# A change to a kernel

A Trainium2 kernel in Tile for eight cores. Each change is traced through the code before it is run; then its result is given, and at the end why.

## The inputs

From the reference program:

~~~python
kernel_name = 'mk_adaln_d1_jaxref_r4_297c4b'
~~~

The reference program's inputs, by name, type and shape, before any split over the cores:

~~~text
L0_attn_hidden_states: bfloat16 [2, 2048, 256]
L0_attn_ln_gamma: bfloat16 [256]
L0_attn_ln_beta: bfloat16 [256]
L0_attn_W_qkv: bfloat16 [768, 256]
L0_attn_b_qkv: bfloat16 [768]
L0_attn_W_out: bfloat16 [256, 256]
L0_attn_b_out: bfloat16 [256]
L0_ffn_gate_w: bfloat16 [8, 256]
L0_ffn_gate_b: bfloat16 [8]
L0_ffn_w1: bfloat16 [8, 256, 256]
L0_ffn_b1: bfloat16 [8, 256]
L0_ffn_w2: bfloat16 [8, 256, 256]
L0_ffn_b2: bfloat16 [8, 256]
L0_ffn_w3: bfloat16 [8, 256, 256]
L0_ffn_b3: bfloat16 [8, 256]
L0_c: bfloat16 [2, 256]
L0_wmod: bfloat16 [256, 1536]
~~~

## The kernel

This version passes the check below.

~~~python
import numpy as np
import concourse.bass as bass
import concourse.tile as tile
from concourse import mybir
from concourse.libnrt import (
    PhysicalAddress,
    get_dma_mask_from_physical,
    logical_to_physical_core_id,
)
from concourse.masks import make_identity
F32 = mybir.dt.float32
BF = mybir.dt.bfloat16
U32 = mybir.dt.uint32
ALU = mybir.AluOpType
ACTF = mybir.ActivationFunctionType
ET = mybir.EngineType
EPS = 1e-5
VW = 17
SLOT = 512 + 2 * 16 * VW
BLOCKS = [(0, 0, 128), (1, 0, 128), (2, 0, 128), (3, 0, 128)]
HALF, POS = (0, 1, 0, 1), (0, 0, 1, 1)
KEYS = [(0, 0), (0, 2), (0, 1), (1, 0), (1, 2), (0, 3), (2, 0), (2, 2), (3, 0), (3, 2)]
KEYS += [(d, t) for d in (1, 2, 3) for t in (1, 3)]
RATE = 0.75
def input_shard_spec():
    return {
        "L0_attn_hidden_states": ("core_a", ("core_b", "hbm"), None),
        "L0_c": ("core_a", None),
    }
def _phys(arm, r):
    chip = arm.logical - arm.logical % 8
    return logical_to_physical_core_id(chip + r, arm.node_id_4, trn_type="TRN2")
def _engines(mask, n, taken=0):
    mine = [e for e in range(16) if (mask & ~taken) >> e & 1][:n]
    assert len(mine) == n
    return sum(1 << e for e in mine)
def kernel(tc, ins, outs):
    nc = tc.nc
    V, S, P, T = nc.vector, nc.scalar, nc.gpsimd, nc.tensor
    g = lambda n: ins["L0_" + n]
    x_d, c_d, wmod_d = g("attn_hidden_states"), g("c"), g("wmod")
    out_d = outs[0]
    nb = len(BLOCKS)
    with (
        tc.sbuf_pool(name="sb", bufs=1) as sb,
        tc.sbuf_pool(name="wk", bufs=2) as wk,
        tc.psum_pool(name="ps", bufs=1) as ps,
    ):
        rot = [6, 7]
        def bank(k, shape, dt=F32, name="bk"):
            return ps.tile(shape, dt, offset=2048 * k, name=name)
        def otile(shape, dt=F32):
            rot.append(rot.pop(0))
            return bank(rot[-1], shape, dt, "o")
        res = sb.tile([128, 4, 256], BF, name="res")
        gbuf = sb.tile([128, 4, 8, 256], BF, name="gbuf")
        rslow = sb.tile([128, 4, 256], BF, name="rslow")
        gslow = sb.tile([128, 4, 8, 256], BF, name="gslow")
        rall = sb.tile([128, 4, 17], F32, name="rall")
        flag = sb.tile([128, 2], BF, name="flag")
        gflag = sb.tile([128, 8, 2], BF, name="gflag")
        ok = sb.tile([1, 1], mybir.dt.int32, name="ok")
        cc = sb.tile([128, 2], BF, name="cc")
        nc.scalar.dma_start(out=cc[:], in_=c_d[0].rearrange("(c p) -> p c", p=128))
        xt = sb.tile([128, 4, 256], BF, name="xt")
        xv = x_d[0].rearrange("(t p) f -> p t f", p=128)
        nc.sync.dma_start(out=xt[:, 0:2], in_=xv[:, 0:2])
        wm = sb.tile([128, 2, 512], BF, name="wm")
        wm2 = sb.tile([128, 2, 1024], BF, name="wm2")
        wmv = wmod_d[:, :].rearrange("(c p) n -> p c n", p=128)
        nc.sync.dma_start(out=wm[:], in_=wmv[:, :, 0:512])
        wqkv = sb.tile([128, 6, 256], BF, name="wqkv")
        wqv = g("attn_W_qkv")[:, :].rearrange("(n p) f -> p n f", p=128)
        nc.sync.dma_start(out=wqkv[:, 0:4], in_=wqv[:, 0:4])
        pcol = sb.tile([128, 10], BF, name="pcol")
        nc.sync.dma_start(out=pcol[:, 0:2], in_=g("attn_ln_gamma")[:].rearrange("(c p) -> p c", p=128))
        nc.sync.dma_start(out=xt[:, 2:4], in_=xv[:, 2:4])
        nc.sync.dma_start(out=wqkv[:, 4:6], in_=wqv[:, 4:6])
        nc.sync.dma_start(out=pcol[:, 2:4], in_=g("attn_ln_beta")[:].rearrange("(c p) -> p c", p=128))
        nc.sync.dma_start(out=pcol[:, 4:10], in_=g("attn_b_qkv")[:].rearrange("(c p) -> p c", p=128))
        tab = np.zeros((128, 14), np.float32)
        par = (np.arange(128) // 16) % 2
        tab[:, 0] = 0.25 * (par == 0)
        tab[:, 1] = 0.25 * (par == 1)
        tab[:, 2:10] = np.arange(8)
        for r in range(4):
            tab[32 * r : 32 * r + 32, 10 + r] = 1.0
        tab_d = nc.inline_tensor(tab)
        ct = sb.tile([128, 14], F32, name="ct")
        nc.sync.dma_start(ct[:], tab_d[:])
        nc.sync.dma_start(out=wm2[:], in_=wmv[:, :, 512:1536])
        wo = sb.tile([128, 2, 256], BF, name="wo")
        nc.sync.dma_start(out=wo[:], in_=g("attn_W_out")[:, :].rearrange("(n p) f -> p n f", p=128))
        rows = sb.tile([24, 256], BF, name="rows")
        nc.sync.dma_start(out=rows[0:8, :], in_=g("ffn_gate_w")[:, :])
        nc.sync.dma_start(out=rows[8:16, :], in_=g("ffn_b1")[:, :])
        nc.sync.dma_start(out=rows[16:24, :], in_=g("ffn_b2")[:, :])
        bo = sb.tile([128, 256], BF, name="bo")
        nc.sync.dma_start(out=bo[:], in_=g("attn_b_out")[:].partition_broadcast(128))
        gateb = sb.tile([128, 8], BF, name="gateb")
        nc.sync.dma_start(out=gateb[:], in_=g("ffn_gate_b")[:].partition_broadcast(128))
        b3 = sb.tile([8, 256], BF, name="b3")
        nc.sync.dma_start(out=b3[:], in_=g("ffn_b3")[:, :])
        w1 = sb.tile([128, 8, 2, 256], BF, name="w1")
        w2 = sb.tile([128, 8, 2, 256], BF, name="w2")
        w3 = sb.tile([128, 8, 2, 256], BF, name="w3")
        order = tc.manual_schedule(engines={ET.PE, ET.Activation, ET.DVE, ET.Pool})
        order.__enter__()
        warm = sb.tile([128, 1], F32, name="warm")
        V.memset(warm[:], 0.0)
        S.activation(warm[:], warm[:], ACTF.Exp)
        negsel = sb.tile([128, 16], F32, name="negsel")
        nhalf = sb.tile([128, 4], F32, name="nhalf")
        V.memset(nhalf[:], -0.5)
        idb = sb.tile([128, 128], BF, name="idb")
        make_identity(nc, idb[:])
        kvs = [[sb.tile([128, SLOT], BF, name=f"kv{d}{x}") for x in "ab"] for d in range(4)]
        def vslot(t):
            return t[:, 512:SLOT].rearrange("p (t h e) -> p t h e", t=2, h=16)
        for x in range(2):
            P.memset(vslot(kvs[0][x])[:, :, :, 16:17], 1.0)
        idf = sb.tile([128, 128], F32, name="idf")
        make_identity(nc, idf[:])
        def rstd(dst, var, sl=slice(0, 128)):
            n = dst.shape[1]
            P.tensor_scalar(dst, var, EPS, None, op0=ALU.add)
            P.tensor_tensor(dst, dst, nhalf[sl, 0:n], op=ALU.pow)
        mv = sb.tile([128, 4, 2], F32, name="mv")
        rs = sb.tile([128, 4], F32, name="rs")
        def ln_stats(dst_mv, src):
            st = wk.tile([128, 6], F32, name="st", bufs=4)
            V.bn_stats(out=st[:], in_=src)
            V.bn_aggr(out=dst_mv, in_=st[:])
        def xhat(t, dst):
            nm = sb.tile([128, 1], F32, name=f"nm{t}")
            P.tensor_scalar(nm[:], mv[:, t, 0:1], rs[:, t : t + 1], -1.0, op0=ALU.mult, op1=ALU.mult)
            S.activation(dst, xt[:, t, :], ACTF.Identity, bias=nm[:], scale=rs[:, t : t + 1])
        ln_stats(mv[:, 0, :], xt[:, 0, :])
        rstd(rs[:, 0:1], mv[:, 0:1, 1])
        ex = sb.tile([128, 2], F32, name="ex")
        S.activation(ex[:], cc[:], ACTF.Exp, scale=-1.0)
        V.tensor_scalar(ex[:], ex[:], 1.0, None, op0=ALU.add)
        V.reciprocal(ex[:], ex[:])
        sbc = sb.tile([128, 2, 2, 128], BF, name="sbc")
        V.tensor_tensor(sbc[:, 0], ex[:].unsqueeze(2).to_broadcast([128, 2, 128]),
                        cc[:].unsqueeze(2).to_broadcast([128, 2, 128]), op=ALU.mult)
        shi = sbc[:, 0, :, 0]
        ln_stats(mv[:, 1, :], xt[:, 1, :])
        rstd(rs[:, 1:2], mv[:, 1:2, 1])
        sa = sb.tile([128, 256], F32, name="sa")
        c1 = sb.tile([128, 256], F32, name="c1")
        pms = [bank(6, [128, 256], name="pm"), bank(7, [128, 256], name="pm")]
        for half in (1, 0):
            for k in range(2):
                T.matmul(pms[half][:], lhsT=sbc[:, 0, k, :], rhs=wm[:, k, half * 256 : half * 256 + 256], start=k == 0, stop=k == 1)
        V.tensor_scalar(c1[:], pms[1][:], 1.0, None, op0=ALU.add)
        S.copy(sa[:], pms[0][:])
        n1 = sb.tile([128, 256], F32, name="n1")
        wT = sb.tile([128, 2, 768], BF, name="wT")
        wTr = sb.tile([128, 2, 512], BF, name="wTr")
        pw = [bank(c, [128, 768], BF, "pw") for c in range(2)]
        for ns in ((0, 1, 2, 3), (4, 5)):
            for c in range(2):
                for n in ns:
                    T.transpose(pw[c][:, n * 128 : n * 128 + 128], wqkv[:, n, c * 128 : c * 128 + 128], idb[:])
        colsa = sb.tile([128, 10], F32, name="colsa")
        def weights():
            V.tensor_copy(colsa[:, 0:2], pcol[:, 0:2])
            for c in range(2):
                S.activation(wT[:, c, :], pw[c][:], ACTF.Copy, scale=colsa[:, c : c + 1])
        def raw():
            V.tensor_copy(colsa[:, 2:10], pcol[:, 2:10])
            for c in range(2):
                S.copy(wTr[:, c, 0:256], pw[c][:, 0:256])
        h = sb.tile([128, 4, 256], F32, name="h")
        ys = sb.tile([128, 4, 256], BF, name="ys")
        xnT = sb.tile([128, 2, 4, 128], BF, name="xnT")
        qp = sb.tile([128, 2, 4, 2, 128], BF, name="qp")
        qz = [sb.tile([128, 4, 2, 2, 128], BF, name=f"qz{t}") for t in range(4)]
        bqc = sb.tile([128, 2], F32, name="bqc")
        mv2s, rs2s = {}, {}
        tmps = {}
        def stats_a(t):
            tmps[t] = tmp = wk.tile([128, 256], F32, name="tmp")
            V.scalar_tensor_tensor(tmp[:], xt[:, t, :], mv[:, t, 0:1], c1[:], op0=ALU.subtract, op1=ALU.mult)
        def stats(t):
            V.scalar_tensor_tensor(h[:, t, :], tmps[t][:], rs[:, t : t + 1], sa[:], op0=ALU.mult, op1=ALU.add)
        def stats2(t):
            mv2s[t] = mv2 = wk.tile([128, 2], F32, name="mv2", bufs=4)
            rs2s[t] = rs2 = wk.tile([128, 1], F32, name="rs2", bufs=4)
            ln_stats(mv2[:], h[:, t, :])
            V.tensor_scalar(rs2[:], mv2[:, 1:2], EPS, None, op0=ALU.add)
            P.tensor_tensor(rs2[:], rs2[:], nhalf[:, 0:1], op=ALU.pow)
        def norm2(t):
            V.tensor_scalar(ys[:, t, :], h[:, t, :], mv2s[t][:, 0:1], rs2s[t][:], op0=ALU.subtract, op1=ALU.mult)
        turned = {}
        def turn(t):
            turned[t] = pt = bank(2 if t == 0 else 7, [128, 256], BF, "pt")
            for c in range(2):
                T.transpose(pt[:, c * 128 : c * 128 + 128], ys[:, t, c * 128 : c * 128 + 128], idb[:])
        def x_evac(t):
            V.tensor_copy(xnT[:, :, t, :], turned[t][:].rearrange("p (c q) -> p c q", c=2))
        def q_mm(t, pq):
            for n in range(2):
                for c in range(2):
                    T.matmul(pq[:, n * 128 : n * 128 + 128], lhsT=wT[:, c, n * 128 : n * 128 + 128],
                             rhs=xnT[:, c, t, :], start=c == 0, stop=c == 1)
        def q_evac(t, pq):
            for n in range(2):
                V.scalar_tensor_tensor(
                    qp[:, n, t], pq[:, n * 128 : n * 128 + 128].unsqueeze(1).to_broadcast([128, 2, 128]),
                    bqc[:, n : n + 1], ct[:, 0:2].unsqueeze(2).to_broadcast([128, 2, 128]),
                    op0=ALU.add, op1=ALU.mult)
        pkvs = {}
        def proj(t):
            if t == 0:
                pkvs["q"] = pq = bank(4, [128, 256], name="pq")
                q_mm(0, pq[:])
            if t == 0:
                pk, pv = bank(3, [128, 256], name="pk")[:], bank(5, [128, 256], name="pv")[:]
            else:
                pkv = bank((0, 5, 6, 6)[t], [128, 512], name="pkv")
                pk, pv = pkv[:, 0:256], pkv[:, 256:512]
            pkvs[t] = pk, pv
            for n in range(2):
                for c in range(2):
                    T.matmul(pk[:, n * 128 : n * 128 + 128], lhsT=wT[:, c, 256 + n * 128 : 384 + n * 128],
                             rhs=xnT[:, c, t, :], start=c == 0, stop=c == 1)
            for c in range(2):
                T.matmul(pv, lhsT=xnT[:, c, t, :], rhs=wT[:, c, 512:768], start=c == 0, stop=c == 1)
        def k_evac(t):
            (S.copy if t == 0 else V.tensor_copy)(kvs[0][HALF[t]][:, 0:512].rearrange("p (n q) -> p n q", n=2)[:, :, POS[t] * 128 : POS[t] * 128 + 128],
                          pkvs[t][0].rearrange("p (n q) -> p n q", n=2))
        def v_evac(t):
            (S.copy if t < 1 else V.tensor_copy)(
                vslot(kvs[0][HALF[t]])[:, POS[t], :, 0:16], pkvs[t][1].rearrange("p (h d) -> p h d", h=16))
        cctx = tc.collective(replica_groups=[list(range(8))], shared_outs=[k[:] for ks in kvs[1:] for k in ks] + [gbuf[:], gslow[:], gflag[:]], sems=9 + nb)
        cx = cctx.__enter__()
        def send(x):
            for arm in tc.SwitchCoreId([ET.Pool]):
                me = arm.logical % 8
                taken = 0
                for d in range(1, 4):
                    ph = _phys(arm, me ^ d)
                    m = _engines(get_dma_mask_from_physical(arm.pa.phys, ph), 5, taken)
                    taken |= m
                    pa = PhysicalAddress.from_phys(ph)
                    cx.remote_dma_fused([bass.RemoteDMATransfer(
                        dma_engine_mask=m, srcs=[kvs[0][x][:]],
                        dsts=[bass.Dst(kvs[d][x][:], rid=pa.rid, pnc=pa.pnc, write_sem=cx.sems[3 * x + d - 1].sem)])])
            for d in range(3):
                cx.wait_inc(cx.sems[3 * x + d], 5, acquire=[kvs[d + 1][x][:]])
        def slot(kt):
            d, t = KEYS[kt]
            return kvs[d][HALF[t]][:]
        def kpos(kt):
            return POS[KEYS[kt][1]]
        def kslot(n, kt):
            o = n * 256 + kpos(kt) * 128
            return slot(kt)[:, o : o + 128]
        cols = sb.tile([128, 2, 24], F32, name="cols")
        ga = sb.tile([128, 256], F32, name="ga")
        gb = sb.tile([128, 256], F32, name="gb")
        gbb = sb.tile([128, 256], BF, name="gbb")
        modc = sb.tile([128, 4], F32, name="modc")
        woT = sb.tile([128, 2, 256], BF, name="woT")
        boe = sb.tile([128, 256], F32, name="boe")
        base = sb.tile([128, 4, 256], F32, name="base")
        wtmp = sb.tile([128, 4, 2, 2, 32], BF, name="wtmp")
        ind = sb.tile([8, 8, 128], BF, name="ind")
        ones = sb.tile([128, 128], BF, name="ones")
        def setup():
            for w, nm in ((w1, "ffn_w1"), (w2, "ffn_w2"), (w3, "ffn_w3")):
                P.tensor_copy(w[0:1, 0, 0, 0:1], kvs[1][1][0:1, 0:1])
                nc.sync.dma_start(out=w[:], in_=g(nm)[:, :, :].rearrange("e (c p) o -> p e c o", p=128))
            sf = sb.tile([128, 2], F32, name="sf")
            V.tensor_tensor(sf[:], ex[:], cc[:], op=ALU.mult)
            V.tensor_tensor(sbc[:, 1], sf[:].unsqueeze(2).to_broadcast([128, 2, 128]), sbc[:, 0], op=ALU.subtract)
            for t in range(4):
                if t:
                    pq = otile([128, 256])
                    q_mm(t, pq[:])
                    q_evac(t, pq[:])
                    yield 0.8, -9
                for r in range(4):
                    V.tensor_scalar(qz[t][:, r], qp[:, :, t], ct[:, 10 + r : 11 + r], None, op0=ALU.mult)
                spread.add(t)
                yield 0.8, -9
            pm2 = otile([128, 2, 256])
            for i, off in enumerate((0, 768)):
                for k in range(4):
                    T.matmul(pm2[:, i], lhsT=sbc[:, k // 2, k % 2, :], rhs=wm2[:, k % 2, off : off + 256], start=k == 0, stop=k == 3)
            src = wk.tile([128, 2, 256], F32, name="gsrc", bufs=1)
            V.tensor_copy(src[:], pm2[:])
            sg = wk.tile([128, 2, 256], F32, name="sg", bufs=1)
            V.tensor_scalar(sg[:], src[:], 0.0, 2.0, op0=ALU.is_ge, op1=ALU.mult)
            V.tensor_scalar(sg[:], sg[:], -1.0, None, op0=ALU.add)
            V.scalar_tensor_tensor(src[:], src[:], -1.0, src[:], op0=ALU.mult, op1=ALU.max)
            for i, dst in enumerate((ga, gb)):
                V.scalar_tensor_tensor(dst[:], src[:, i], 0.25, sg[:, i], op0=ALU.max, op1=ALU.mult)
            yield 1.2, 0.3
            pv = otile([128, 2, 256], BF)
            for c in range(2):
                for n in range(2):
                    T.transpose(pv[:, c, n * 128 : n * 128 + 128], wqkv[:, 4 + n, c * 128 : c * 128 + 128], idb[:])
            V.tensor_copy(wTr[:, :, 256:512], pv[:])
            yield 1.2, 0.3
            woN = sb.tile([128, 2, 256], BF, name="woN")
            pw = otile([128, 2, 256], BF)
            for c in range(2):
                for n in range(2):
                    T.transpose(pw[:, c, n * 128 : n * 128 + 128], wo[:, n, c * 128 : c * 128 + 128], idb[:])
            V.tensor_copy(woN[:], pw[:])
            for i in range(4):
                V.tensor_copy(wtmp[:, i], wo[:, i % 2, :].rearrange("o (t r e) -> o r t e", t=2, r=4)[:, 2 * (i // 2) : 2 * (i // 2) + 2])
            yield 1.2, 0.3
            pbv = otile([128, 2])
            for n in range(2):
                for c in range(2):
                    T.matmul(pbv[:, n : n + 1], lhsT=wTr[:, c, 256 + n * 128 : 384 + n * 128], rhs=pcol[:, 2 + c : 3 + c],
                             start=c == 0, stop=c == 1)
            bvc = sb.tile([128, 2], F32, name="bvc")
            V.tensor_tensor(bvc[:], pbv[:], colsa[:, 8:10], op=ALU.add)
            bvb = sb.tile([128, 2, 128], BF, name="bvb")
            V.tensor_copy(bvb[:], bvc[:].unsqueeze(2).to_broadcast([128, 2, 128]))
            yield 0.6, -9
            pb = otile([128, 256])
            for c in range(2):
                T.matmul(pb[:], lhsT=bvb[:, c, :], rhs=woN[:, c, :], start=c == 0, stop=c == 1)
            V.tensor_tensor(boe[:], pb[:], bo[:], op=ALU.add)
            for t in range(4):
                P.tensor_tensor(base[:, t, :], h[:, t, :], boe[:], op=ALU.add)
                P.tensor_tensor(base[:, t, :], base[:, t, :], ga[:], op=ALU.mult)
                P.tensor_tensor(base[:, t, :], base[:, t, :], xt[:, t, :], op=ALU.add)
            yield 0.6, -9
            pw = otile([128, 2, 256], BF)
            for c in range(2):
                for n in range(2):
                    T.transpose(pw[:, c, n * 128 : n * 128 + 128], wtmp[:, 2 * c + n].rearrange("p a b c -> p (a b c)"), idb[:])
            V.tensor_tensor(woT[:], pw[:], ga[:].unsqueeze(1).to_broadcast([128, 2, 256]), op=ALU.mult)
            yield 0.6, -9
            pt = otile([128, 2, 24], BF)
            for c in range(2):
                T.transpose(pt[:, c, :], rows[:, c * 128 : c * 128 + 128], idb[0:24, 0:24])
            V.tensor_copy(cols[:], pt[:])
            yield 0.6, -9
            pc = otile([128, 4])
            for j in range(4):
                off = 256 + 128 * j
                for k in range(2):
                    T.matmul(pc[:, j : j + 1], lhsT=wm2[:, k, off : off + 128], rhs=shi[:, k : k + 1], start=k == 0, stop=k == 1)
            V.tensor_copy(modc[:, 0:2], pc[:, 0:2])
            V.tensor_scalar(modc[:, 2:4], pc[:, 2:4], 1.0, None, op0=ALU.add)
            V.tensor_copy(gbb[:], gb[:])
            V.tensor_copy(ind[:], idb[0:8, 0:8].unsqueeze(2).to_broadcast([8, 8, 128]))
            V.memset(ones[:], 1.0)
            V.tensor_tensor(b3[:], b3[:], gbb[0:8], op=ALU.mult)
            yield 0.6, -9
            for e in range(8):
                V.tensor_tensor(w3[:, e], w3[:, e], gbb[:].unsqueeze(1).to_broadcast([128, 2, 256]), op=ALU.mult)
                yield 0.6, -9
        sent = []
        def flush_out(b):
            blk, p0, nq = BLOCKS[b]
            od = out_d[:, :, :].rearrange("a (r b p) f -> b p (a r) f", r=4, p=128)
            nc.sync.dma_start(out=od[blk][p0 : p0 + nq], in_=gbuf[p0 : p0 + nq, blk])
        tail = []
        def finish(b):
            if slow:
                return
            blk, p0, nq = BLOCKS[b]
            sl = slice(p0, p0 + nq)
            if b == nb - 1:
                for k in range(2):
                    hs = slice(64 * k, 64 * k + 64)
                    inc = cx.remote_dma_broadcast_einops(
                        gbuf[hs, blk], res[hs, blk, :], remote_sem=cx.sems[(6 + b, 8 + nb)[k]], repeat="R p f -> S p R f")
                    cx.wait_inc(cx.sems[(6 + b, 8 + nb)[k]], inc, acquire=[gbuf[hs, blk]])
                flush_out(b - 1)
                return
            sent.append(cx.remote_dma_broadcast_einops(
                gbuf[sl, blk], res[sl, blk, :], remote_sem=cx.sems[6 + b], repeat="R p f -> S p R f"))
            if b:
                flush_out(b - 1)
            cx.wait_inc(cx.sems[6 + b], sent[b], acquire=[gbuf[sl, blk]])
        slow = []
        gated = set()
        def guard():
            cl = wk.tile([128, 68], F32, name="cl", bufs=1)
            flat = rall[:].rearrange("p a b -> p (a b)")
            c2 = wk.tile([128, 68], F32, name="c2", bufs=1)
            P.tensor_scalar(cl[:], flat, 1e-33, None, op0=ALU.is_ge)
            P.tensor_scalar(c2[:], flat, 1e30, None, op0=ALU.is_le)
            P.tensor_tensor(c2[:], cl[:], c2[:], op=ALU.mult)
            return c2
        def guard2(c2):
            V.tensor_reduce(flag[:, 0:1], c2[:], axis=mybir.AxisListType.X, op=ALU.min)
            P.tensor_copy(flag[:, 1:2], flag[:, 0:1])
            fsent = cx.remote_dma_broadcast_einops(
                gflag[:], flag[:], remote_sem=cx.sems[6 + nb], repeat="R p f -> S p R f")
            cx.wait_inc(cx.sems[6 + nb], fsent, acquire=[gflag[:]])
        def verdict():
            pf = otile([1, 16])
            T.matmul(pf[:], lhsT=ones[:, 0:1], rhs=gflag[:].rearrange("p a b -> p (a b)"), start=True, stop=True)
            return pf
        def verdict2(pf):
            okf = wk.tile([1, 1], F32, name="okf", bufs=1)
            V.tensor_reduce(okf[:], pf[:], axis=mybir.AxisListType.X, op=ALU.min)
            V.tensor_scalar(ok[:], okf[:], 127.5, None, op0=ALU.is_ge)
        def redo():
            slow.append(True)
            V.tensor_scalar(negsel[:], idb[:, 0:16], -1.0, None, op0=ALU.mult)
            V.tensor_tensor(negsel[:], negsel[:], idb[:, 16:32], op=ALU.subtract)
            nonlocal ctx
            for b, (t, p0, nq) in enumerate(BLOCKS):
                ctx = bank(5, [128, 512], name="ctx")
                V.memset(ctx[:], 0.0)
                sl = slice(p0, p0 + nq)
                m = wk.tile([128, 16], F32, name="rowmax")
                part = wk.tile([128, 8], F32, name="part")
                for hd in range(16):
                    n, r, par_ = hd // 8, hd % 8 // 2, hd % 2
                    for s in range(8):
                        sp = bank(s % 4, [128, 256], name="smax")
                        T.matmul(sp[sl], lhsT=qz[t][:, r, n, par_, sl], rhs=kvs[s // 2][s % 2][:, n * 256 : n * 256 + 256],
                                 start=True, stop=True)
                        V.tensor_reduce(part[sl, s : s + 1], sp[sl], axis=mybir.AxisListType.X, op=ALU.max)
                    V.tensor_reduce(m[sl, hd : hd + 1], part[sl], axis=mybir.AxisListType.X, op=ALU.max)
                mp = wk.tile([128, 128], BF, name="mparts")
                V.memset(mp[:], 0.0)
                V.tensor_copy(mp[sl, 0:16], m[sl])
                V.tensor_tensor(m[sl], m[sl], mp[sl, 0:16], op=ALU.subtract)
                V.tensor_copy(mp[sl, 16:32], m[sl])
                mt = otile([128, 128], BF)
                T.transpose(mt[:], mp[:], idb[:])
                mz = wm2[:].rearrange("p a (b c) -> p (a b) c", c=128)
                for hd in range(16):
                    V.tensor_scalar(mz[:, hd, 0:nq], mt[:, sl], negsel[:, hd : hd + 1], None, op0=ALU.mult)
                for kt in range(16):
                    pts = []
                    for r in range(4):
                        sp = bank(r, [128, 4 * nq], name="sslow")
                        for n in range(2):
                            T.matmul(sp[:, n * 2 * nq : (n + 1) * 2 * nq].rearrange("p (a q) -> p a q", a=2),
                                     lhsT=kslot(n, kt), rhs=qz[t][:, r, n, :, sl], start=True, stop=False)
                            T.matmul(sp[:, n * 2 * nq : (n + 1) * 2 * nq].rearrange("p (a q) -> p a q", a=2),
                                     lhsT=ones[:], rhs=mz[:, 8 * n + 2 * r : 8 * n + 2 * r + 2, 0:nq], start=False, stop=True)
                        pt = wk.tile([128, 1536], BF, name="pt", bufs=6)
                        S.activation(pt[:, 0 : 4 * nq], sp[:], ACTF.Exp)
                        pts.append(pt)
                    for r in range(4):
                        for ii in range(4):
                            hd = 8 * (ii // 2) + 2 * r + ii % 2
                            T.matmul(ctx[32 * ii : 32 * ii + VW, r * nq : r * nq + nq],
                                     lhsT=vslot(slot(kt))[:, kpos(kt), hd, :], rhs=pts[r][:, ii * nq : ii * nq + nq],
                                     start=kt == 0 and r == 0, stop=kt == 15, skip_group_check=True)
                for _ in post(b):
                    pass
                for _ in side.pop():
                    pass
            inc = 0
            for blk in range(4):
                inc += cx.remote_dma_broadcast_einops(
                    gslow[:, blk], rslow[:, blk, :], remote_sem=cx.sems[7 + nb], repeat="R p f -> S p R f")
            cx.wait_inc(cx.sems[7 + nb], inc, acquire=[gslow[:]])
            od = out_d[:, :, :].rearrange("a (r b p) f -> b p (a r) f", r=4, p=128)
            for blk in range(4):
                nc.sync.dma_start(out=od[blk], in_=gslow[:, blk])
        kept, early = [], []
        def keep(n):
            if tail and not slow:
                if not kept:
                    kept.append(bank(2, [128, 512], name="keep"))
                for _ in range(n):
                    T.matmul(kept[0][:], lhsT=idb[:], rhs=w1[:, 0].rearrange("p a b -> p (a b)"),
                             start=True, stop=True)
        def post(b):
            blk, p0, nq = BLOCKS[b]
            sl = slice(p0, p0 + nq)
            cT = early[0] if early and not slow else wk.tile([128, 4, 128], BF, name="cT")
            r0 = 2 if early and not slow else 0
            src = ctx[:, 0 : 4 * nq].rearrange("p (r q) -> p r q", r=4)
            V.tensor_copy(cT[:, r0:, 0:nq], src[:, r0:])
            keep(3)
            yield 0.6, 0.1
            tp = otile([128, 16, 32], BF)
            for r in range(4):
                T.transpose(tp[sl, 4 * r : 4 * r + 4, :].rearrange("p a b -> p (a b)"), cT[:, r, 0:nq], idb[:])
            rden = rall[:, blk, 0:16]
            V.reciprocal(rden[sl], tp[sl, :, 16])
            cn = wk.tile([128, 16, 16], BF, name="cn")
            V.tensor_tensor(cn[sl], tp[sl, :, 0:16], rden[sl].unsqueeze(2).to_broadcast([nq, 16, 16]), op=ALU.mult)
            keep(4)
            yield 0.6, 0.2
            tp2 = otile([128, 2, 128], BF)
            cnf = cn[sl].rearrange("p a b -> p (a b)")
            for c in range(2):
                T.transpose(tp2[:, c, 0:nq], cnf[:, c * 128 : c * 128 + 128], idb[sl, sl])
            cnT = wk.tile([128, 2, 128], BF, name="cnT")
            V.tensor_copy(cnT[:, :, 0:nq], tp2[:, :, 0:nq])
            keep(2)
            yield 0.2, 0.2
            ao = otile([128, 256])
            for c in range(2):
                T.matmul(ao[sl], lhsT=cnT[:, c, 0:nq], rhs=woT[:, c, :], start=c == 0, stop=c == 1)
            x1 = wk.tile([128, 256], F32, name="x1", bufs=4)
            V.tensor_tensor(x1[sl], ao[sl], base[sl, blk, :], op=ALU.add)
            mv = wk.tile([128, 2], F32, name="mvp")
            st = wk.tile([128, 6], F32, name="stp")
            V.bn_stats(out=st[sl], in_=x1[sl])
            V.bn_aggr(out=mv[sl], in_=st[sl])
            rs = rall[:, blk, 16:17]
            V.tensor_scalar(rs[sl], mv[sl, 1:2], EPS, None, op0=ALU.add)
            P.tensor_tensor(rs[sl], rs[sl], nhalf[sl, 0:1], op=ALU.pow)
            yield 0.9, 1.9
            keep(8)
            if b == nb - 1 and not slow:
                c2 = guard()
            z = wk.tile([128, 256], F32, name="z")
            V.tensor_scalar(z[sl], x1[sl], mv[sl, 0:1], rs[sl], op0=ALU.subtract, op1=ALU.mult)
            h2f = wk.tile([128, 2, 128], F32, name="h2f")
            h2 = wk.tile([128, 2, 128], BF, name="h2", bufs=4)
            zts = []
            for c in range(2):
                zt = otile([128, 128])
                T.transpose(zt[:, 0:nq], z[sl, c * 128 : c * 128 + 128], idf[sl, sl])
                if tail and not slow:
                    zts.append(zt)
                    if c:
                        S.activation(h2[:, 1, :], zt[:], ACTF.Identity, scale=modc[:, 3:4], bias=modc[:, 1:2])
                    else:
                        V.tensor_scalar(h2[:, 0, :], zt[:], modc[:, 2:3], modc[:, 0:1], op0=ALU.mult, op1=ALU.add)
                else:
                    V.tensor_scalar(h2f[:, c, 0:nq], zt[:, 0:nq], modc[:, 2 + c : 3 + c], modc[:, c : c + 1],
                                    op0=ALU.mult, op1=ALU.add)
            if zts:
                for c in range(2):
                    V.tensor_scalar(h2f[:, c, :], zts[c][:], modc[:, 2 + c : 3 + c], modc[:, c : c + 1],
                                    op0=ALU.mult, op1=ALU.add)
            else:
                V.tensor_copy(h2[:, :, 0:nq], h2f[:, :, 0:nq])
            cw = wk.tile([128, 8], F32, name="cw", bufs=4)
            cwT = wk.tile([8, 128], BF, name="cwT", bufs=4)
            def gate_a():
                lgp = otile([128, 8])
                for c in range(2):
                    T.matmul(lgp[sl], lhsT=h2f[:, c, 0:nq], rhs=cols[:, c, 0:8], start=c == 0, stop=c == 1)
                lg = wk.tile([128, 8], F32, name="lg")
                V.tensor_tensor(lg[sl], lgp[sl], gateb[sl], op=ALU.add)
                mx = wk.tile([128, 8], F32, name="mx")
                V.max(out=mx[sl], in_=lg[sl])
                ix = wk.tile([128, 8], U32, name="ix")
                V.max_index(out=ix[sl], in_max=mx[sl], in_values=lg[sl])
                ixf = wk.tile([128, 2], F32, name="ixf")
                V.tensor_copy(ixf[sl], ix[sl, 0:2])
                nm = wk.tile([128, 1], F32, name="nm")
                V.tensor_scalar(nm[sl], mx[sl, 0:1], -1.0, None, op0=ALU.mult)
                return lg, nm, ixf
            def gate_b(lg, nm, ixf):
                pe = wk.tile([128, 8], F32, name="pe")
                den = wk.tile([128, 1], F32, name="den")
                S.activation(pe[sl], lg[sl], ACTF.Exp, bias=nm[sl], accum_out=den[sl])
                return pe, den, ixf
            def gate2(pe, den, ixf):
                V.reciprocal(den[sl], den[sl])
                m2 = wk.tile([128, 8], F32, name="m2")
                P.tensor_scalar(cw[sl], ct[sl, 2:10], ixf[sl, 0:1], pe[sl, 0:1], op0=ALU.is_equal, op1=ALU.mult)
                P.tensor_scalar(m2[sl], ct[sl, 2:10], ixf[sl, 1:2], pe[sl, 1:2], op0=ALU.is_equal, op1=ALU.mult)
                cwb = wk.tile([128, 8], BF, name="cwb")
                P.tensor_tensor(cw[sl], cw[sl], m2[sl], op=ALU.add)
                P.tensor_scalar(cw[sl], cw[sl], den[sl], None, op0=ALU.mult)
                P.tensor_copy(cwb[sl], cw[sl])
                return cwb
            def bias3(cwb):
                cwp = otile([8, 128], BF)
                T.transpose(cwp[:, 0:nq], cwb[sl], idb[sl, sl])
                (S.copy if tail and not slow else V.tensor_copy)(cwT[:, 0:nq], cwp[:, 0:nq])
            if tail:
                side.append(ffn(b, h2, x1, cw, cwT))
            yield 1.2, 0.7
            ga_ = gate_a()
            if not tail:
                side.append(ffn(b, h2, x1, cw, cwT))
                ready[side[-1]] = max(clock["dve"], clock["t"] + 0.3) + 0.5
            yield 0.7, 0.5
            gt = gate_b(*ga_)
            yield 0.1, 0.6
            cwb = gate2(*gt)
            if b == nb - 1 and not slow:
                guard2(c2)
            yield 0.1, 1.0
            for _ in range(6 if tail and not slow else 0):
                yield 0, 0
            bias3(cwb)
            keep(2)
            gated.add((bool(slow), b))
            yield 0.2, 0
        def ffn(b, h2, x1, cw, cwT):
            blk, p0, nq = BLOCKS[b]
            sl = slice(p0, p0 + nq)
            acc = wk.tile([128, 256], F32, name="acc", bufs=2)
            ep = 256 // nq
            count = [0]
            def layer(p, w, src, bcol):
                po = otile([128, ep, 2, nq])
                for j in range(ep):
                    for o in range(2):
                        for c in range(2):
                            T.matmul(po[:, j, o, :], lhsT=w[:, p * ep + j, c, o * 128 : o * 128 + 128],
                                     rhs=src(j)[:, c, 0:nq], start=c == 0, stop=c == 1)
                dst = wk.tile([128, ep, 2, nq], BF, name="hid", bufs=6)
                count[0] += 1
                for j in range(ep):
                    for o in range(2):
                        bias = cols[:, o, bcol + p * ep + j : bcol + p * ep + j + 1]
                        if tail and count[0] % 2:
                            S.activation(dst[:, j, o, :], po[:, j, o, :], ACTF.Relu, bias=bias)
                        else:
                            V.tensor_scalar(dst[:, j, o, :], po[:, j, o, :], bias, 0.0, op0=ALU.add, op1=ALU.max)
                return dst
            def layer3(e, srcs):
                po = otile([128, 2, 256])
                for j in range(2):
                    for c in range(2):
                        T.matmul(po[sl, j], lhsT=srcs[j][:, c, :], rhs=w3[:, e + j, c, :], start=c == 0, stop=c == 1)
                for j in range(2):
                    dst = (rslow if slow else res)[sl, blk, :] if e + j == 7 else acc[sl]
                    V.scalar_tensor_tensor(dst, po[sl, j], cw[sl, e + j : e + j + 1], acc[sl], op0=ALU.mult, op1=ALU.add)
            h1, hh2 = {}, {}
            np_ = 8 // ep
            if tail and not slow and b == nb - 1:
                for p in range(np_):
                    h1[p] = layer(p, w1, lambda j: h2[:], 8)
                    yield 0, 0
                for p in range(4):
                    hh2[p] = layer(p, w2, lambda j: h1[p][:, j], 16)
                    yield 0, 0
                while (bool(slow), b) not in gated:
                    yield 0, 0
                cwbc = wk.tile([128, 8, 128], BF, name="cwbc", bufs=1)
                for k in range(2):
                    pcw = otile([128, 4, 128])
                    for e in range(4):
                        T.matmul(pcw[:, e], lhsT=ind[:, 4 * k + e, :], rhs=cwT[:], start=True, stop=True)
                    S.copy(cwbc[:, 4 * k : 4 * k + 4], pcw[:])
                keep(2)
                pz = bank(5, [128, 256], name="pz")
                T.matmul(pz[:], lhsT=cwT[:], rhs=b3[:], start=True, stop=False)
                for p in range(np_):
                    hs = wk.tile([128, 2, 2, 128], BF, name="hs", bufs=4)
                    V.tensor_tensor(hs[:], hh2[p][:], cwbc[:, 2 * p : 2 * p + 2].unsqueeze(2).to_broadcast([128, 2, 2, 128]), op=ALU.mult)
                    if p == 0:
                        pf = verdict()
                    elif p == 3:
                        verdict2(pf)
                    for j in range(2):
                        for c in range(2):
                            T.matmul(pz[:], lhsT=hs[:, j, c, :], rhs=w3[:, 2 * p + j, c, :], start=False,
                                     stop=(p, j, c) == (3, 1, 1))
                V.tensor_tensor(res[:, blk, :], pz[:], x1[:], op=ALU.add)
                finish(b)
                return
            for p in range(np_ + 2):
                if p < np_:
                    h1[p] = layer(p, w1, lambda j: h2[:], 8)
                    yield 1.04, -9
                if 1 <= p < np_ + 1:
                    hh2[p - 1] = layer(p - 1, w2, lambda j: h1[p - 1][:, j], 16)
                    yield 1.04, -9
                while p == 2 and (bool(slow), b) not in gated:
                    yield 0, -9
                if p == 2:
                    pz = otile([128, 256])
                    T.matmul(pz[sl], lhsT=cwT[:, 0:nq], rhs=b3[:], start=True, stop=True)
                    V.tensor_tensor(acc[sl], pz[sl], x1[sl], op=ALU.add)
                    yield 0.5, -9
                if 2 <= p:
                    for k in range(0, ep, 2):
                        layer3((p - 2) * ep + k, [hh2[p - 2][:, k], hh2[p - 2][:, k + 1]])
                        yield 0.9, -9
                    if b == nb - 1 and not slow and p == 3:
                        verdict()
            finish(b)
        jobs = []
        for b, (t, p0, nq) in enumerate(BLOCKS):
            w = 128 // nq
            jobs += [(b, tuple(range(kt, kt + w)), r) for kt in range(0, 16, w) for r in range(4)]
        units = []
        for b in range(nb):
            mine = [j for j in jobs if j[0] == b]
            while mine:
                n = 2 if len(units) % 2 or len(mine) in (2, 4) else 3
                units.append(mine[:n])
                mine = mine[n:]
        spread = set()
        side, chain = [setup()], []
        def qk(u, js, dense):
            sp = bank(3 * (u % 2), [128, 1024 if u % 2 else 1536], name="sp")
            cur = [[] for _ in js]
            for jj, (b, kts, r) in enumerate(js):
                t, p0, nq = BLOCKS[b]
                for k, kt in enumerate(kts):
                    for n in range(2):
                        o = jj * 512 + k * 4 * nq + n * 2 * nq
                        dst = sp[:, o : o + 2 * nq].rearrange("p (a q) -> p a q", a=2)
                        if dense and t in spread:
                            cur[jj].append((dst, kslot(n, kt), qz[t][:, r, n, :, p0 : p0 + nq]))
                        else:
                            cur[jj].append((dst, kslot(n, kt)[32 * r : 32 * r + 32, :],
                                            qp[32 * r : 32 * r + 32, n, t, :, p0 : p0 + nq]))
            for m in range(max(len(c) for c in cur)):
                for c in cur:
                    if m < len(c):
                        T.matmul(c[m][0], lhsT=c[m][1], rhs=c[m][2], start=True, stop=True)
            return sp
        def pvm(js, pt):
            for jj, (b, kts, r) in enumerate(js):
                t, p0, nq = BLOCKS[b]
                for k, kt in enumerate(kts):
                    for ii in range(4):
                        hd = 8 * (ii // 2) + 2 * r + ii % 2
                        o = jj * 512 + k * 4 * nq + ii * nq
                        T.matmul(ctx[32 * ii : 32 * ii + VW, r * nq : r * nq + nq],
                                 lhsT=vslot(slot(kt))[:, kpos(kt), hd, :], rhs=pt[:, o : o + nq],
                                 start=kt == 0 and r == 0, stop=kt == 15, skip_group_check=True)
                if kts[-1] == 15 and r == 3:
                    gen = post(b)
                    chain.append(gen)
                    advance(gen, chain)
                    return True
        ready, clock = {}, {"t": 0.0, "dve": 0.0}
        def advance(gen, queue):
            w = next(gen, None)
            if w is None:
                queue.remove(gen)
                return False
            cost, lat = w
            clock["dve"] = max(clock["dve"], clock["t"] + 0.3) + cost
            ready[gen] = clock["dve"] + lat
            return True
        clock["c"] = 0.0
        def chain_step():
            if chain and ready.get(chain[0], 0) <= clock["t"]:
                advance(chain[0], chain)
        def ffn_active():
            return side and side[0].__name__ == "ffn" and ready.get(side[0], 0) <= clock["t"]
        def step(u):
            chain_step()
            setting = side and side[0].__name__ == "setup"
            clock["c"] = min(clock["c"] + (1.0 if setting or u >= 84 else RATE), 2.0)
            if side and ready.get(side[0], 0) <= clock["t"] and clock["c"] >= 1.0:
                clock["c"] -= 1.0
                if not advance(side[0], side) and side:
                    advance(side[0], side)
        pend = []
        def unit(u):
            clock["u"] = u
            js = units[u]
            dense = (u > 7 and u % 2 == 1) or (u > 7 and not ffn_active() and (u % 4 == 0 or u > 98))
            sp = qk(u, js, dense)
            pt = wk.tile([128, 1536], BF, name="pt", bufs=6)
            n = 512 * len(js)
            S.activation(pt[:, 0:n], sp[:, 0:n], ACTF.Exp)
            if u > 3:
                chain_step()
            if u % 2 == 0 and u > 4:
                while len(pend) > 1:
                    if pvm(*pend.pop(0)):
                        break
                clock["t"] += 0.6
            if u > 3:
                step(u)
            clock["t"] += 0.44 * n / 512 + 0.05 - (0.6 if u % 2 == 0 and u > 4 else 0)
            pend.append((js, pt))
        pb0 = bank(7, [128, 2], name="pb0")
        idt = bank(6, [128, 512], name="idt")
        def idle(n):
            for _ in range(n):
                T.matmul(idt[:], lhsT=idb[:], rhs=wm[:, 0, :], start=True, stop=True)
        stats_a(0)
        weights()
        stats(0)
        stats2(0)
        xhat(1, n1[:])
        raw()
        ln_stats(mv[:, 2, :], xt[:, 2, :])
        rstd(rs[:, 2:3], mv[:, 2:3, 1])
        norm2(0)
        P.tensor_tensor(n1[:], n1[:], c1[:], op=ALU.mult)
        P.tensor_tensor(h[:, 1, :], n1[:], sa[:], op=ALU.add)
        idle(6)
        turn(0)
        ln_stats(mv[:, 3, :], xt[:, 3, :])
        x_evac(0)
        for n in range(2):
            for c in range(2):
                T.matmul(pb0[:, n : n + 1], lhsT=wTr[:, c, n * 128 : n * 128 + 128], rhs=pcol[:, 2 + c : 3 + c],
                         start=c == 0, stop=c == 1)
        proj(0)
        stats_a(2)
        stats(2)
        stats2(2)
        rstd(rs[:, 3:4], mv[:, 3:4, 1])
        V.tensor_tensor(bqc[:], pb0[:], colsa[:, 4:6], op=ALU.add)
        q_evac(0, pkvs["q"][:])
        k_evac(0)
        v_evac(0)
        idle(3)
        unit(0)
        norm2(2)
        turn(2)
        stats2(1)
        x_evac(2)
        proj(2)
        stats_a(3)
        norm2(1)
        turn(1)
        k_evac(2)
        unit(1)
        stats(3)
        x_evac(1)
        v_evac(2)
        stats2(3)
        send(0)
        proj(1)
        unit(2)
        k_evac(1)
        norm2(3)
        turn(3)
        v_evac(1)
        unit(3)
        x_evac(3)
        proj(3)
        k_evac(3)
        v_evac(3)
        send(1)
        ctx = bank(5, [128, 512], name="ctx")
        V.memset(ctx[:], 0.0)
        for u in range(4, len(units)):
            unit(u)
        rot[:] = [6, 7, 0, 1, 3, 4]
        tail.append(True)
        for p in pend[:-1]:
            pvm(*p)
        assert all(r > 1 for _, _, r in pend[-1][0])
        early.append(wk.tile([128, 4, 128], BF, name="cT"))
        V.tensor_copy(early[0][:, 0:2], ctx[:, 0:256].rearrange("p (r q) -> p r q", r=2))
        keep(3)
        pvm(*pend[-1])
        while chain or side:
            for queue in (chain, side):
                for gen in queue[:2] if queue is chain else queue[:1]:
                    advance(gen, queue)
        order.__exit__(None, None, None)
        okv = nc.values_load(ok[0:1, 0:1], min_val=0, max_val=1)
        with tc.If(okv == 0) as cmp:
            redo()
        with cmp.Else():
            od = out_d[:, :, :].rearrange("a (r b p) f -> b p (a r) f", r=4, p=128)
            for k, eng in enumerate((nc.sync, nc.scalar)):
                hs = slice(64 * k, 64 * k + 64)
                eng.dma_start(out=od[3][hs], in_=gbuf[hs, 3])
        cctx.__exit__(None, None, None)
~~~

## The check

Each version is built for the chip and then run in the instruction-level simulator with its race detector on. The run must end, and the outputs must be finite and agree with the reference within bounds. A version can fail by a data race, a semaphore race, a deadlock, NaN or inf, wrong values, a read of memory that it has not written, or a refusal by the build. The simulator fills memory that was never written with NaN and refuses most reads of bytes that still belong to an earlier tile. Tile gives a tile its slot at its first write; tiles of one tag take their slots in the order in which the code first writes them, while other ready work may be reordered; a deadlock over slots is found when the kernel is built. The race detector takes semaphore waits and drains, with what follows from them, as order. Queue order serves between TensorE's matmuls and transposes, except in the row-tile case below; on another engine it does not order a compute instruction's write after an earlier compute instruction's read, whatever the distance. It also counts as data races, when nothing orders them, two engines on one PSUM bank and 32-partition quadrant, reads included; two matmuls from different row tiles of one tiling mode into one bank and quadrant; and two Pool instructions in which different Q7 cores both read or both write the same 16 partitions, the cores being counted from each operand's start partition. A wait on an engine's compute instruction covers its earlier compute instructions. Most reads of SBUF or PSUM bytes last written under another tensor's name are refused, padding included.

## Change 1, to the kernel above

~~~diff
--- before.py
+++ after.py
@@ -18,9 +18,9 @@
 VW = 17
 SLOT = 512 + 2 * 16 * VW
 BLOCKS = [(0, 0, 128), (1, 0, 128), (2, 0, 128), (3, 0, 128)]
-HALF, POS = (0, 1, 0, 1), (0, 0, 1, 1)
-KEYS = [(0, 0), (0, 2), (0, 1), (1, 0), (1, 2), (0, 3), (2, 0), (2, 2), (3, 0), (3, 2)]
-KEYS += [(d, t) for d in (1, 2, 3) for t in (1, 3)]
+HALF, POS = (0, 0, 1, 1), (0, 1, 0, 1)
+KEYS = [(0, 0), (0, 1), (0, 2), (0, 3)]
+KEYS += [(d, t) for x in (0, 2) for d in (1, 2, 3) for t in (x, x + 1)]
 RATE = 0.75
 def input_shard_spec():
     return {
@@ -689,7 +689,7 @@
         for b in range(nb):
             mine = [j for j in jobs if j[0] == b]
             while mine:
-                n = 2 if len(units) % 2 or len(mine) in (2, 4) else 3
+                n = 2 if len(units) % 2 or not units or len(mine) in (2, 4) else 3
                 units.append(mine[:n])
                 mine = mine[n:]
         spread = set()
@@ -797,38 +797,38 @@
                 T.matmul(pb0[:, n : n + 1], lhsT=wTr[:, c, n * 128 : n * 128 + 128], rhs=pcol[:, 2 + c : 3 + c],
                          start=c == 0, stop=c == 1)
         proj(0)
-        stats_a(2)
-        stats(2)
-        stats2(2)
-        rstd(rs[:, 3:4], mv[:, 3:4, 1])
         V.tensor_tensor(bqc[:], pb0[:], colsa[:, 4:6], op=ALU.add)
         q_evac(0, pkvs["q"][:])
         k_evac(0)
         v_evac(0)
-        idle(3)
+        stats2(1)
+        rstd(rs[:, 3:4], mv[:, 3:4, 1])
+        stats_a(2)
         unit(0)
+        unit(1)
+        norm2(1)
+        turn(1)
+        stats(2)
+        x_evac(1)
+        proj(1)
+        stats2(2)
+        k_evac(1)
+        unit(2)
+        v_evac(1)
+        send(0)
+        stats_a(3)
         norm2(2)
         turn(2)
-        stats2(1)
+        stats(3)
         x_evac(2)
         proj(2)
-        stats_a(3)
-        norm2(1)
-        turn(1)
+        stats2(3)
         k_evac(2)
-        unit(1)
-        stats(3)
-        x_evac(1)
+        unit(3)
         v_evac(2)
-        stats2(3)
-        send(0)
-        proj(1)
-        unit(2)
-        k_evac(1)
+        unit(4)
         norm2(3)
         turn(3)
-        v_evac(1)
-        unit(3)
         x_evac(3)
         proj(3)
         k_evac(3)
@@ -836,7 +836,7 @@
         send(1)
         ctx = bank(5, [128, 512], name="ctx")
         V.memset(ctx[:], 0.0)
-        for u in range(4, len(units)):
+        for u in range(5, len(units)):
             unit(u)
         rot[:] = [6, 7, 0, 1, 3, 4]
         tail.append(True)
~~~

### Trace

1. Diff, hunk by hunk.
 - Hunk 1: `HALF, POS` and `KEYS` remap token tiles to `kvs` halves and key order.
 - Hunk 2: the first unit takes 2 jobs instead of 3.
 - Hunk 3: the opening is reordered (stats, turns on bank 7, `proj` on banks 5 and 6, units 0 to 4), `idle(3)` is dropped, and `unit(4)` moves ahead of `turn(3)`, `proj(3)` and `send(1)`.
 - Hunk 4: the main loop starts at 5.

2. Hunk 1: do the keys cover everything? Four own keys come first. For x=0 come (1,0),(1,1),(2,0),(2,1),(3,0),(3,1), and x=2 gives six more, so 16 distinct keys. Tiles 0 and 1 fill `kvs[0][0]` at positions 0 and 1; tiles 2 and 3 fill `kvs[0][1]`. `send(0)` now needs tiles 0 and 1, and it stands after `v_evac(1)`. `send(1)` follows `v_evac(3)`. The mapping is consistent on every core, since `kslot`, `k_evac` and `v_evac` all use the same tables.

3. Hunk 2: unit sizes for b=0. There are 64 jobs, taken as u0=2, u1=2, u2=3, u3=2 and so on. After the first two units 60 remain, which is twelve pairs of 3+2; the last five go as 3 and 2 at u24 and u25. That is 26 units, the same count as before (twelve 3+2 pairs, then 2 and 2), so the parity of later blocks and the last assertion are untouched.
 u0's pool tile is [128, 1536] and only 1024 columns are written; the Exp reads `sp[:, 0:n]` with n=1024. No unwritten PSUM is read there.

4. Key availability in the opening.
 - u0 and u1: kt0, r0 to r3, after `k_evac(0)` and `q_evac(0, ...)`.
 - u2: kt1 r0 to r2 = tile 1, after `k_evac(1)`.
 - u3: kt1 r3 and kt2 r0, after `k_evac(2)`.
 - u4: kt2 r1 to r3, tile 2.
 - u5: kt3, after `k_evac(3)`.
 Each key is written before its matmul in program order, and Tile supplies the semaphores.

5. Norm chain and banks. `stats2(1)` reads `h[:, 1, :]`, already produced by the Pool add. `stats(2)` follows `stats_a(2)`, and `stats(3)` follows `stats_a(3)` with `rstd` of tile 3 earlier. `tmp` has two buffers and is consumed in order. u1 writes banks 3 and 4 after `k_evac(0)` and `q_evac` read them; `turn(1)` takes bank 7 after the `bqc` add read `pb0`. These hand-overs are tile dependencies, closed by program order plus generated waits.

6. What else does `unit(4)` do? It is the first unit with `if u > 3: step(u)`. In `step(4)`, `side` is `[setup()]`, so `setting` holds and `clock["c"]` becomes min(0.0+1.0, 2.0)=1.0. `ready.get(side[0], 0)` is 0, not above `clock["t"]`. Hence `advance(side[0], side)` runs `setup` to its first yield, right inside `unit(4)`.
 `chain` is empty, and `u > 4` fails, so neither `pvm` nor `ctx` is touched.

7. The first segment of `setup` begins with `P.tensor_copy(w[0:1, 0, 0, 0:1], kvs[1][1][0:1, 0:1])`, three times. Who writes `kvs[1][1]` before it? The local memset covers only `vslot(kvs[0][x])`. The only producer is a peer's half-1 transfer, acquired in `send(1)` by `cx.wait_inc(cx.sems[3 * x + d], 5, acquire=[kvs[d + 1][x][:]])`, with x=1, d=0, semaphore 3. `send(0)` waits only semaphores 0 to 2, for half 0.
 Previously u=4 ran after `send(1)`. Now `send(1)` comes after `unit(4)`.

8. Could the scheduler move the copy later? `tc.manual_schedule` lists `ET.Pool`, so the Pool queue keeps the written order: the copies precede `send(1)`. Waiting on the peer's data is not possible for a read placed ahead of the acquiring wait; Tile would see the later acquire as a write following the read. Moreover every core runs the same order, and each issues its half-1 send only after its own copies and after `proj(3)`. At the read, the bytes normally have not been delivered: they are never-written memory.
 The rest of the segment, `qz[0]` from `qp` among it, is sound.

9. Secondary consequences. The peer's remote write to `kvs[1][1]` is also unordered against this early read, so a data race exists between cores. The copied element of `w1`, `w2` and `w3` is later overwritten by the weight load, so the final values would not be harmed by that element itself. The fault is the read, not the arithmetic.

10. Weighing: the read is certain, because the clock credit reaches 1.0 on the first step. It precedes any arrival, so the uninitialised read is met before the competing remote write that would expose the race. Next likeliest are a race report and NaN on the way. The forecast is a failure by reading unwritten memory.

Verdict before the run: it reads memory that it has not written, or goes out of bounds (chance of passing: 5 in 100).

### Result

The version read memory that it had not written, or went out of bounds.

~~~text
concourse.bass_interp.WorkerFailure: Worker process crashed during simulation: 2 (exit code 1), 6 (exit code 1)
Worker 2 raised RuntimeError: Attempt to read data for sbuf tensor kv1b_161 (id: 36) accessed memory that's uninitialized
(The other workers' errors are in this exception's `raised`, and on stderr.)
~~~

## Trying a fix

Step 7 found it. The message's worker 2 and `kv1b_161` tie it to `kvs[1][1]`, half 1 at `d` = 1. The repair holds back only the call of `step` in `unit(4)` and makes it after `send(1)`, so `unit(4)` keeps its early place.

~~~diff
--- before.py
+++ after.py
@@ -769,5 +769,5 @@
                         break
                 clock["t"] += 0.6
-            if u > 3:
+            if u > 4:
                 step(u)
             clock["t"] += 0.44 * n / 512 + 0.05 - (0.6 if u % 2 == 0 and u > 4 else 0)
@@ -837,4 +837,5 @@
         ctx = bank(5, [128, 512], name="ctx")
         V.memset(ctx[:], 0.0)
+        step(4)
         for u in range(5, len(units)):
             unit(u)
~~~

The three Pool copies now follow the acquire of `kvs[1][1]`, so they wait for semaphore 3. Units 5 onward meet `setup` at the same segment as in the passing kernel, so `rot`, the blocks and the tail keep their pattern. The model clock is slightly later at the first step, which `-9` absorbs. A race or a wait cycle in the reordered opening, hidden by the early crash, is the main remaining risk. Chance of passing: 85 in 100.

The patched version passed the check.

The pass confirms that starting `setup()` after `send(1)` cures the fault; the patched version was not run on a chip. It gives up the start of `setup()` inside `unit(4)`, ahead of `turn(3)` and `proj(3)`. By the code the guard alone already places the copies after `send(1)`, while `step(4)` keeps the later pace. "worker 2 and `kv1b_161` tie it": only the tensor's name identifies the buffer.

## Why change 1 failed

A read such as this Pool copy's may not come before the first write of its bytes: that rule is the check's. `cx.wait_inc` by default holds no engine; this core's later accesses to the buffers in `acquire=` wait for the count. In the original kernel `send(1)` stood before unit 4 and so protected the copy.

Likely only the checker objects: the copied element is overwritten by the weight `dma_start`, so a chip's results would not depend on it (not run).

The trace in hindsight. Steps 6 to 8 decided it, and they hold. The recount agrees: 16 keys, 26 units for block 0, kt2 r1 to r3 in u4.

Step 10's "It precedes any arrival" is proved by the code only for the first core to copy in each pair `me`, `me ^ 1`. The result settles that the read is refused. The cross-core race in step 9 is not in the printed message; the patched version lacks that early read, since its copy follows the acquire in `send(1)`.

To carry over. When units are moved ahead of a send whose `wait_inc` acquires remote buffers, check which side generators those units start through index thresholds, and whether their first reads touch a buffer not yet acquired.
